# A change to a kernel

A Trainium2 kernel in raw Bass. Each change is traced through the code before it is run; then its result is given, and at the end why.

## The inputs

From the reference program:

~~~python
kernel_name = 'mk_cond_resid_d4_seqx_r4_373c39'
~~~

The reference program's inputs, by name, type and shape:

~~~text
x: float32 [8, 256, 512]
cond_2048: float32 [8, 512]
L0_cond_Wq: float32 [256, 256]
L0_cond_Wk: float32 [256, 256]
L0_cond_Wv: float32 [256, 256]
L0_cond_b: float32 [1]
L1_cond_Wq: float32 [256, 256]
L1_cond_Wo: float32 [256, 256]
L2_cond_W_ih: float32 [512, 1536]
L2_cond_W_hh: float32 [512, 1536]
L2_cond_b_ih: float32 [1536]
L2_cond_b_hh: float32 [1536]
L3_cond_rms_weight: float32 [512]
L3_cond_Wk: float32 [512, 512]
L3_cond_Wo: float32 [512, 512]
L3_cond_ln_gamma: float32 [512]
L3_cond_ln_beta: float32 [512]
~~~

## The kernel

This version passes the check below. Parts that the changes do not touch are left out, as marked.

~~~python
import concourse.bass as bass
from concourse import mybir
from contextlib import ExitStack
def attention_layers(nc, xT, xt_in, x, mask, wq0, wk0, wv0, b0, wq1, wo1, ident_in):
    fp32 = mybir.dt.float32
    f32r = mybir.dt.float32r
    ALU = mybir.AluOpType
    ACT = mybir.ActivationFunctionType
    AX = mybir.AxisListType
    P = 128
    B, T = x.shape[2], x.shape[3]
    CH = x.shape[1] * P
    KC = T // P
    NEG = 1e30
    DH = (16, 32)
    SCALE = (1.0 / 4.0, float(1.0 / 32.0 ** 0.5))
    HEADS = (CH // DH[0], CH // DH[1])
    UNITS = [(0, g) for g in range(4)] + [(1, g) for g in range(2)]
    NU = len(UNITS)
    SLOTS = NU * KC
    LAST0, LAST1 = 3, 5
    OFF = [0 if L == 0 else -1 for L, g in UNITS]
    PROD = (3 * DH[0], 3 * DH[1])
    MAXROWS = (PROD[0] + 3, PROD[1] + 1)
    ROWS = (MAXROWS[0] + 2, MAXROWS[1] + 2)
    with ExitStack() as ctx:
        def sb(name, shape, dt=fp32):
            return ctx.enter_context(nc.sbuf_tensor(name, shape, dt))
        def pb(name, shape, dt=fp32):
            return ctx.enter_context(nc.psum_tensor(name, shape, dt))
        def sem(name):
            return ctx.enter_context(nc.semaphore(name))
        def dram(name, shape, dt):
            return nc.dram_tensor(name, shape, dt, kind="Internal").ap()
        xin = sb("xin", [P, 2, T])
        x1 = sb("x1", [P, 2, T])
        w0 = sb("w0", [P, 3, 2, CH])
        w1 = sb("w1", [P, 2, 2, CH])
        ident = sb("ident", [P, P])
        ones = sb("ones", [P, 32])
        zero = sb("zero", [16, P])
        sel = sb("sel", [P, 4])
        K0 = sb("K0", [P, HEADS[0] // 2, T], f32r)
        Q0 = sb("Q0", [P, HEADS[0] // 2, T], f32r)
        K1 = sb("K1", [P, HEADS[1], T], f32r)
        Q1 = sb("Q1", [P, HEADS[1], T], f32r)
        SIDES = ("q0", "k0", "k1", "q1")
        hi = {s: sb(f"hi_{s}", [P, 2, T], f32r) for s in SIDES}
        lo = {s: sb(f"lo_{s}", [P, 2, T], f32r) for s in SIDES}
        va = sb("va", [P, KC, HEADS[0], 17])
        vb = sb("vb", [P, KC, CH])
        mbc = sb("mbc", [P, T])
        anyc = sb("anyc", [P, 1])
        mx = sb("mx", [P, NU, 16])
        nm = sb("nm", [16, 2, P])
        nmp = sb("nmp", [16, 2, 2, P], f32r)
        ident_r = sb("ident_r", [P, P], f32r)
        pr = sb("pr", [P, 2, 4, T])
        raw = sb("raw", [P, T])
        rawd = sb("rawd", [P, T])
        rd = sb("rd", [P, 16])
        yT = [sb(f"yT{L}", [P, KC, CH]) for L in range(2)]
        ctxs = sb("ctxs", [P, 2, T])
        m8, mb8, t8 = raw[0:B, :], rawd[0:B, :], ctxs[0:B, 0, :]
        any8, b8 = sb("any8", [B, 1]), sb("b8", [B, 1])
        rows8 = Q1[0:B]
        d_any = dram("d_any", [B, 1], fp32)
        d_rows = dram("d_rows", [B, 6, T], fp32)
        d_piece = {s: dram(f"d_{s}", [2, DH[int(s[1])], HEADS[int(s[1])], T], fp32) for s in SIDES}
        MX = [pb(f"MX{i}", [P, T]) for i in range(3)]
        ST = [pb(f"ST{i}", [P, T]) for i in range(3)]
        AV = pb("AV", [P, T])
        DN = pb("DN", [P, T])
        weights, const, masks_in, masks_out, xT_in = (sem(n) for n in ("weights", "const", "masks_in", "masks_out", "xT_in"))
        mx_mm, mx_red, mxT_mm, nm_row, nm_split = (sem(n) for n in ("mx_mm", "mx_red", "mxT_mm", "nm_row", "nm_split"))
        st_mm, exped, av_mm, raw_ev, rawd_ev = (sem(n) for n in ("st_mm", "exped", "av_mm", "raw_ev", "rawd_ev"))
        den_mm, fin_mm, rden, yn = (sem(n) for n in ("den_mm", "fin_mm", "rden", "yn"))
        proj_mm, hi_ev, lo_ev, q1_ev = (sem(n) for n in ("proj_mm", "hi_ev", "lo_ev", "q1_ev"))
        v_mm, v_ev, back_mm, x1_sum, ctx_ev, out_mm, xT_sum, y0_added = (sem(n) for n in (
            "v_mm", "v_ev", "back_mm", "x1_sum", "ctx_ev", "out_mm", "xT_sum", "y0_added"))
        xin_in, xres_in, mbc_in = (sem(n) for n in ("xin_in", "xres_in", "mbc_in"))
        nm_dma = [sem(f"nm_dma{w}") for w in range(NU)]
        stacked = [sem(f"stacked{w}") for w in range(NU)]
        STACK = [16 * (12 if L == 0 else 6) for L, g in UNITS]
        piece_out = {s: sem(f"piece_out_{s}") for s in SIDES}
        def there(b):
            return 0 <= b < B
        LEAD = 7
        def at_slot(s):
            w, kc = divmod(s, KC)
            (u, qb, o), = [(u, qb, OFF[u] + (1 if KC * u - LEAD + qb < 0 else 0))
                           for u in range(NU) for qb in range(KC) if (KC * u - LEAD + qb) % SLOTS == s]
            top = [("max", (u, qb, i), o) for i in range(4)]
            pw, pk = divmod((s - 1) % SLOTS, KC)
            st = [("score", (w, kc, i), OFF[w]) for i in range(4)]
            steps = [st[0], top[0], st[1], top[1], ("av", (pw, pk), OFF[pw] - (1 if s == 0 else 0))]
            if qb == 0:
                before = (u - 1) % NU
                t = KC * before - LEAD + KC
                steps.append(("maxT", (before,), OFF[before] + (1 if t < 0 else 0)))
            steps += [st[2], top[2], st[3], top[3]]
            if kc == 1:
                before = (w - 1) % NU
                o = OFF[before] - (1 if w == 0 else 0)
                if UNITS[before][0] == 1:
                    steps.append(("den", (before,), o))
                steps.append(("finish", (before,), o))
            extra = {0: [("proj", ("k1", 0), -1)], 1: [("proj", ("k1", 1), -1)],
                     2: [("proj", ("q0", 0), 1)], 3: [("proj", ("q0", 1), 1)],
                     4: [("proj", ("k0", 0), 1)], 5: [("proj", ("k0", 1), 1)],
                     6: [("back", (1, 0), -2), ("back", (1, 1), -2)], 7: [("out", (0,), -2)], 8: [("out", (1,), -2)],
                     9: [("values", (1, 0), -1)], 10: [("values", (1, 1), -1)],
                     18: [("back", (0, 0), 0), ("back", (0, 1), 0)],
                     19: [("values", (0, 0), 1)], 20: [("values", (0, 1), 1)]}
            return steps + extra.get(s, [])
        PLAN = [step for s in range(SLOTS) for step in at_slot(s)]
        ORDER = [(name, a, it + o) for it in range(-1, B + 2) for name, a, o in PLAN if there(it + o)]
        number = {}
        totals = {}
        for name, a, b in ORDER:
            kinds = [name]
            if name in ("back", "values"):
                kinds.append((name, a[0]))
            if name == "av" and a[1] == KC - 1:
                kinds.append("raw")
                if UNITS[a[0]][0] == 1:
                    kinds.append("rawd")
            for k in kinds:
                totals[k] = totals.get(k, 0) + 1
                number[k, a, b] = totals[k]
        def wait(eng, signal, kind, a, b, per=1):
            n = number.get((kind, a, b))
            if n is not None:
                eng.wait_ge(signal, n * per)
        def wait_count(eng, signal, n):
            if n > 0:
                eng.wait_ge(signal, n)
        def free(name, a):
            return {"max": (mx_red, "max"), "maxT": (nm_row, "maxT"), "den": (rden, "finish"), "finish": (yn, "finish"),
                    "proj": (lo_ev, "proj"), "values": (v_ev, "values"), "out": (xT_sum, "out"),
                    "back": ((x1_sum, ctx_ev)[a[0]], ("back", a[0])) if name == "back" else None}.get(name)
        class Walk:
            def __init__(self, eng):
                self.eng = eng
            def clear(self):
                if self.prior is not None:
                    signal, kind, a, b = self.prior
                    wait(self.eng, signal, kind, a, b)
            def run(self, handlers):
                users, bank = [None] * len(MX), 0
                for name, a, b in ORDER:
                    self.prior = self.bank = None
                    if free(name, a) is not None:
                        self.prior, self.bank = users[bank], MX[bank]
                        users[bank] = (*free(name, a), a, b)
                        bank = (bank + 1) % len(MX)
                    if name in handlers:
                        handlers[name](b, self.bank, *a)
        CONST = 7
        UNIT_AT = {number["maxT", (u,), b]: (u, b) for u in range(NU) for b in range(B)}
        def rows_sent(eng, n):
            if n > 0:
                u, b = UNIT_AT[n]
                eng.wait_ge(nm_dma[u], 32 * (b + 1))
        block = ctx.enter_context(nc.Block())
        @block.sync
        def _(sp):
            sp.dma_start(m8[:], mask).then_inc(masks_in, 16)
            sp.dma_start(b8[:], b0.rearrange("(a n) -> a n", a=1).to_broadcast([B, 1])).then_inc(masks_in, 16)
            for i, d in enumerate((wq0, wk0, wv0)):
                sp.dma_start(w0[:, i], d).then_inc(weights, 16)
            def load_in(b):
                if not there(b):
                    return
                wait(sp, v_mm, "values", (0, 1), b - 1)
                sp.dma_start(xin[:], x[:, :, b, :]).then_inc(xin_in, 16)
                wait(sp, lo_ev, "proj", ("q0", 1), b - 1)
                sp.dma_start(anyc[:], d_any[b:b + 1, :].to_broadcast([P, 1])).then_inc(xin_in, 16)
            for i, d in enumerate((wq1, wo1)):
                sp.dma_start(w1[:, i], d).then_inc(weights, 16)
            sp.dma_start(ident[:], ident_in).then_inc(weights, 16)
            sp.wait_ge(masks_out, 13)
            sp.dma_start(d_any, any8[:]).then_inc(masks_in, 16)
            sp.dma_start(d_rows, rows8[:, 0:6].bitcast(fp32)).then_inc(masks_in, 16)
            sp.wait_ge(masks_in, 64)
            load_in(0)
            def ones_rows(to, n):
                sp.dma_start(to.bitcast(fp32), d_rows[0:1, 5:6, :].to_broadcast([2, n, T])).then_inc(const, 16)
            for h in range(2):
                ones_rows(K0[64 * h + MAXROWS[0]:64 * h + ROWS[0], :, :], HEADS[0] // 2)
            ones_rows(K1[MAXROWS[1]:ROWS[1], :, :], HEADS[1])
            sp.dma_start(xT[:], xt_in).then_inc(xT_in, 16)
            sp.wait_ge(const, 48 + CONST)
            def pieces(b, s):
                for w in range(NU):
                    if UNITS[w][0] == int(s[1]) and there(b - 1):
                        sp.wait_ge(stacked[w], STACK[w] * b)
                for m in range(2):
                    if s == "q1":
                        sp.wait_ge(q1_ev, 2 * (b + 1))
                    else:
                        wait(sp, lo_ev, "proj", (s, m), b)
                    for j, half in enumerate((hi, lo)):
                        to = d_piece[s][j].rearrange("d (m h) t -> m h d t", m=2)[m]
                        sp.dma_start(to, half[s][:, m].bitcast(fp32)).then_inc(piece_out[s], 16)
            def stack(b, w):
                L, g = UNITS[w]
                qs, ks = (("q0", "k0"), ("q1", "k1"))[L]
                sp.wait_ge(piece_out[qs], 64 * (b + 1))
                sp.wait_ge(piece_out[ks], 64 * (b + 1))
                wait(sp, st_mm, "score", (w, KC - 1, 3), b - 1)
                n = DH[L]
                def put(to, src):
                    sp.dma_start(to.bitcast(fp32), src).then_inc(stacked[w], 16)
                qd, kd = (d_piece[s].rearrange("j d h t -> (j d) h t") for s in (qs, ks))
                if L == 0:
                    for h in range(2):
                        of = slice(4 * g + h, 4 * g + h + 3, 2)
                        at, pair = 64 * h, slice(2 * g, 2 * g + 2)
                        put(K0[at:at + 2 * n, pair, :], kd[:, of, :])
                        put(K0[at + 2 * n:at + 3 * n, pair, :], kd[0:n, of, :])
# ... lines 222 to 224 left out
                        put(Q0[at + 3 * n:at + 3 * n + 3, pair, :], d_rows[b:b + 1, 3:4, :].to_broadcast([3, 2, T]))
                else:
                    of = slice(4 * g, 4 * g + 4)
                    put(K1[0:2 * n, of, :], kd[:, of, :])
                    put(K1[2 * n:3 * n, of, :], kd[0:n, of, :])
                    put(Q1[0:n, of, :], qd[0:n, of, :])
                    put(Q1[n:3 * n, of, :], qd[:, of, :])
                    put(K1[3 * n:3 * n + 1, of, :], d_rows[b:b + 1, 0:1, :].to_broadcast([1, 4, T]))
                    put(Q1[3 * n:3 * n + 1, of, :], d_rows[b:b + 1, 4:5, :].to_broadcast([1, 4, T]))
            for it in range(-1, B + 1):
                if there(it - 1):
# ... lines 236 to 242 left out
                if there(it):
                    wait(sp, proj_mm, "proj", ("k1", 1), it - 1)
                    sp.dma_start(x1[:], x[:, :, it, :]).then_inc(xres_in, 16)
                if there(it + 1):
# ... lines 247 to 252 left out
        def _(pool):
# ... lines 254 to 259 left out
            def split_row(b, bank, u):
                L, g = UNITS[u]
                n = number["maxT", (u,), b]
                q = n % 2
                pool.wait_ge(nm_row, n)
                rows_sent(pool, n - 2)
                pool.tensor_tensor(nmp[:, q, 0], nm[:, q], zero[:], ALU.add).then_inc(nm_split, 1)
                pool.wait_ge(nm_split, 2 * n - 1)
                pool.tensor_tensor(nmp[:, q, 1], nm[:, q], nmp[:, q, 0].bitcast(fp32), ALU.subtract).then_inc(nm_split, 1)
                for j in range(2):
                    pool.wait_ge(nm_split, 2 * n - 1 + j)
                    if L == 0:
                        r = MAXROWS[0] + j
                        to = Q0[r:r + 65:64, 2 * g:2 * g + 2, :]
                    else:
                        r = MAXROWS[1] + j
                        to = Q1[r:r + 1, 4 * g:4 * g + 4, :]
                    pool.dma_start(to.rearrange("r h t -> r (h t)").bitcast(fp32), nmp[:, q, j].bitcast(fp32)).then_inc(nm_dma[u], 16)
            def proj(b, bank, s, m):
                if s == "k1" and m == 1:
                    pool.wait_ge(mbc_in, 16 * (b + 1))
                    wait(pool, lo_ev, "proj", ("k1", 1), b)
                    wait_count(pool, piece_out["q1"], 64 * b)
                    mb = mbc[:].rearrange("p (a t) -> p a t", a=1).to_broadcast([P, 2, T])
                    pool.tensor_tensor(hi["q1"][:], hi["k1"][:].bitcast(fp32), mb, ALU.mult).then_inc(q1_ev, 1)
                    pool.tensor_tensor(lo["q1"][:], lo["k1"][:].bitcast(fp32), mb, ALU.mult).then_inc(q1_ev, 1)
            def back(b, bank, L, m):
                if L == 0 and m == 0:
                    if b == 0:
                        pool.wait_ge(xT_in, 16)
                    wait(pool, yn, "finish", (LAST0,), b)
                    o = xT[:, :, :, b]
                    pool.tensor_tensor(o, o, yT[0][:], ALU.add).then_inc(y0_added, 1)
            pool.wait_ge(const, 48 + CONST)
            Walk(pool).run(dict(maxT=split_row, proj=proj, back=back))
        @block.vector
        def _(dve):
# ... lines 297 to 301 left out
            dve.tensor_scalar(mb8[:], m8[:], NEG, -NEG, ALU.mult, ALU.add).then_inc(mo, 1)
            dve.tensor_scalar(b8[:], b8[:], 1.0 / SCALE[0], None, ALU.mult).then_inc(mo, 1)
            dve.tensor_copy(rows8[:, 4], m8[:]).then_inc(mo, 1)
            dve.tensor_scalar(rows8[:, 5], m8[:], 0.0, 1.0, ALU.mult, ALU.add).then_inc(mo, 1)
# ... lines 306 to 312 left out
            dve.tensor_tensor(rows8[:, 2], t8[:], rows8[:, 1].bitcast(fp32), ALU.subtract).then_inc(mo, 4)
            def max_(b, bank, u, qb, i):
                wait(dve, mx_mm, "max", (u, qb, i), b)
                col = 8 * (i % 2) + 4 * (i // 2) + qb if UNITS[u][0] == 0 else 4 * i + qb
                dve.reduce_max(mx[:, u, col:col + 1], bank[:, :], AX.X).then_inc(mx_red, 1)
            def inverse(b, u, den):
                wait_count(dve, yn, number["finish", (u,), b] - 1)
                dve.reciprocal(rd[:].rearrange("p (q i) -> p q i", q=KC), den).then_inc(rden, 1)
            def den(b, bank, u):
                wait(dve, den_mm, "den", (u,), b)
                inverse(b, u, bank[:, 0:16].rearrange("p (q i) -> p q i", q=KC))
            def finish(b, bank, u):
                L, g = UNITS[u]
                dh = DH[L]
                y = bank[:, :].rearrange("p (q i d) -> p q i d", q=KC, i=4)
                wait(dve, fin_mm, "finish", (u,), b)
                if L == 0:
                    inverse(b, u, y[:, :, :, 16])
                wait(dve, rden, "finish", (u,), b)
                if u == 0 and there(b - 1):
                    dve.wait_ge(y0_added, b)
                o = yT[L][:, :, 4 * dh * g:4 * dh * (g + 1)].rearrange("p q (i d) -> p q i d", i=4)
                by = rd[:].rearrange("p (q i a) -> p q i a", q=KC, a=1).to_broadcast([P, KC, 4, dh])
                dve.tensor_tensor(o, y[:, :, :, 0:dh], by, ALU.mult).then_inc(yn, 1)
            def proj(b, bank, s, m):
                wait(dve, hi_ev, "proj", (s, m), b)
                wait_count(dve, piece_out[s], 64 * b)
                if s == "q0":
                    dve.scalar_tensor_tensor(lo[s][:, m], bank[:, :], anyc[:, 0:1], hi[s][:, m].bitcast(fp32), ALU.mult, ALU.subtract).then_inc(lo_ev, 1)
                else:
                    if s == "k1":
                        wait_count(dve, q1_ev, 2 * b)
                        wait(dve, v_mm, "values", (1, 1), b - 1)
                    dve.tensor_tensor(lo[s][:, m], bank[:, :], hi[s][:, m].bitcast(fp32), ALU.subtract).then_inc(lo_ev, 1)
            def back(b, bank, L, m):
                if L == 0:
                    dve.wait_ge(xres_in, 16 * (b + 1))
                    wait(dve, back_mm, "back", (0, m), b)
                    dve.tensor_tensor(x1[:, m], x1[:, m], bank[:, :], ALU.add).then_inc(x1_sum, 1)
            def out_(b, bank, m):
                wait(dve, out_mm, "out", (m,), b)
                dve.wait_ge(y0_added, b + 1)
                o = xT[:, 2 * m:2 * m + 2, :, b]
                dve.tensor_tensor(o, o, bank[:, :].rearrange("p (c o) -> p c o", c=2), ALU.add).then_inc(xT_sum, 1)
            dve.wait_ge(const, 48 + CONST)
            Walk(dve).run({"max": max_, "den": den, "finish": finish, "proj": proj, "back": back, "out": out_})
        @block.scalar
        def _(act):
            def score(b, bank, w, kc, i):
                n = number["score", (w, kc, i), b]
                wait_count(act, av_mm, number["av", (w, kc), b] - 2)
                act.wait_ge(st_mm, n)
                act.activation(pr[:, kc % 2, i], ST[n % 3][:, :], ACT.Exp, scale=SCALE[UNITS[w][0]]).then_inc(exped, 1)
            def av(b, bank, w, kc):
                if kc != KC - 1:
                    return
                wait_count(act, fin_mm, number["raw", (w, kc), b] - 1)
                wait(act, av_mm, "av", (w, kc), b)
                act.copy(raw[:], AV[:, :]).then_inc(raw_ev, 1)
                if UNITS[w][0] == 1:
                    act.copy(rawd[:], DN[:, :]).then_inc(rawd_ev, 1)
            def max_row(b, bank, u):
                n = number["maxT", (u,), b]
                act.wait_ge(mxT_mm, n)
                rows_sent(act, n - 2)
                act.activation(nm[:, n % 2], bank[0:16, 0:P], ACT.Copy, scale=-1.0).then_inc(nm_row, 1)
            def proj(b, bank, s, m):
                wait(act, proj_mm, "proj", (s, m), b)
                wait_count(act, piece_out[s], 64 * b)
                if s == "q0":
                    act.wait_ge(xin_in, 32 * (b + 1))
                    act.activation(hi[s][:, m], bank[:, :], ACT.Copy, scale=anyc[:, 0:1]).then_inc(hi_ev, 1)
                else:
                    if s == "k1":
                        wait_count(act, q1_ev, 2 * b)
                        wait(act, v_mm, "values", (1, 1), b - 1)
                    act.copy(hi[s][:, m], bank[:, :]).then_inc(hi_ev, 1)
            def values(b, bank, L, m):
                wait(act, v_mm, "values", (L, m), b)
                wait(act, av_mm, "av", ((LAST0, LAST1)[L], KC - 1), b - 1)
                o = (va[:, 2 * m:2 * m + 2, :, 0:16] if L == 0 else vb[:, 2 * m:2 * m + 2, :])
                i = bank[:, :].rearrange("p (k h d) -> p k h d", k=2, h=16) if L == 0 else bank[:, :].rearrange("p (k h) -> p k h", k=2)
                act.copy(o, i).then_inc(v_ev, 1)
            def back(b, bank, L, m):
                if L == 1:
                    wait(act, back_mm, "back", (1, m), b)
                    act.copy(ctxs[:, m], bank[:, :]).then_inc(ctx_ev, 1)
            act.wait_ge(const, 48 + CONST)
            Walk(act).run({"score": score, "av": av, "maxT": max_row, "proj": proj, "values": values, "back": back})
        @block.tensor
        def _(pe):
            def tok(c):
                return slice(c * P, (c + 1) * P)
            def head(L, g, i, n):
                if L == 0:
                    return slice(64 * (i % 2), 64 * (i % 2) + n), 2 * g + i // 2
                return slice(0, n), 4 * g + i
            def max_(b, bank, u, qb, i):
                L, g = UNITS[u]
                if qb == 0 and i == 0:
                    pe.wait_ge(stacked[u], STACK[u] * (b + 1))
                walk.clear()
                K, Q = ((K0, Q0), (K1, Q1))[L]
                r, h = head(L, g, i, MAXROWS[L])
                pe.matmul(bank[:, :], Q[r, h, tok(qb)], K[r, h, :], start=True, stop=True).then_inc(mx_mm, 1)
            def max_t(b, bank, u):
                wait(pe, mx_red, "max", (u, KC - 1, 3), b)
                walk.clear()
                pe.matmul(bank[0:16, 0:P], mx[:, u, :], ident[:], start=True, stop=True).then_inc(mxT_mm, 1)
            def score(b, bank, w, kc, i):
                L, g = UNITS[w]
                n = number["score", (w, kc, i), b]
                if kc == 0 and i == 0:
                    pe.wait_ge(nm_dma[w], 32 * (b + 1))
                wait_count(pe, exped, n - 3)
                K, Q = ((K0, Q0), (K1, Q1))[L]
                r, h = head(L, g, i, ROWS[L])
                pe.matmul(ST[n % 3][:, :], K[r, h, tok(kc)], Q[r, h, :], start=True, stop=True).then_inc(st_mm, 1)
            def av(b, bank, w, kc):
                L, g = UNITS[w]
                if kc == 0:
                    wait_count(pe, raw_ev, number["raw", (w, KC - 1), b] - 1)
                    if L == 1:
                        wait_count(pe, rawd_ev, number["rawd", (w, KC - 1), b] - 1)
                    wait(pe, v_ev, "values", (L, 1), b)
                wait(pe, exped, "score", (w, kc, 3), b)
                for i in range(4):
                    h = 4 * g + i
                    r = slice(32 * i, 32 * i + (17 if L == 0 else 32))
                    v = va[:, kc, h, :] if L == 0 else vb[:, kc, 32 * h:32 * h + 32]
                    last = pe.matmul(AV[r, :], v, pr[:, kc % 2, i, :], start=kc == 0, stop=kc == KC - 1)
                if L == 1:
                    for i in range(4):
                        last = pe.matmul(DN[32 * i:32 * i + 32, :], ones[:], pr[:, kc % 2, i, :], start=kc == 0, stop=kc == KC - 1)
                last.then_inc(av_mm, 1)
            def den(b, bank, u):
                wait(pe, rawd_ev, "rawd", (u, KC - 1), b)
                walk.clear()
                for qb in range(KC):
                    last = pe.matmul(bank[:, 4 * qb:4 * qb + 4], rawd[:, tok(qb)], sel[:], start=True, stop=True)
                last.then_inc(den_mm, 1)
            def finish(b, bank, u):
                wait(pe, raw_ev, "raw", (u, KC - 1), b)
                walk.clear()
                for qb in range(KC):
                    last = pe.transpose(bank[:, tok(qb)], raw[:, tok(qb)], ident[:])
                last.then_inc(fin_mm, 1)
            def proj(b, bank, s, m):
                w_, src = (w1[:, 0], x1) if s == "k1" else (w0[:, 0 if s == "q0" else 1], xin)
                if s == "k1":
                    wait(pe, x1_sum, ("back", 0), (0, 1), b)
                else:
                    pe.wait_ge(xin_in, 32 * (b + 1))
                walk.clear()
                for k in range(2):
                    last = pe.matmul(bank[:, :], w_[:, k, m * P:(m + 1) * P], src[:, k, :], start=k == 0, stop=k == 1)
                last.then_inc(proj_mm, 1)
            def values(b, bank, L, m):
                if L == 1:
                    wait(pe, lo_ev, "proj", ("k1", 1), b)
                walk.clear()
                for h in range(2):
                    if L == 0:
                        for k in range(2):
                            last = pe.matmul(bank[:, h * CH:(h + 1) * CH], xin[:, k, tok(2 * m + h)], w0[:, 2, k, :], start=k == 0, stop=k == 1)
                    else:
                        for k in range(2):
                            for half in (hi, lo):
                                last = pe.matmul(bank[:, h * CH + k * P:h * CH + (k + 1) * P], half["k1"][:, k, tok(2 * m + h)], ident_r[:],
                                                 start=half is hi, stop=half is lo)
                last.then_inc(v_mm, 1)
            def back(b, bank, L, m):
                wait(pe, yn, "finish", ((LAST0, LAST1)[L],), b)
                walk.clear()
                for qb in range(KC):
                    last = pe.transpose(bank[:, tok(qb)], yT[L][:, qb, m * P:(m + 1) * P], ident[:])
                last.then_inc(back_mm, 1)
            def out_(b, bank, m):
                wait(pe, ctx_ev, ("back", 1), (1, 1), b)
                walk.clear()
                for h in range(2):
                    for k in range(2):
                        last = pe.matmul(bank[:, h * CH:(h + 1) * CH], ctxs[:, k, tok(2 * m + h)], w1[:, 1, k, :], start=k == 0, stop=k == 1)
                last.then_inc(out_mm, 1)
            pe.wait_ge(weights, 96)
            pe.wait_ge(const, 48 + CONST)
            walk = Walk(pe)
            walk.run({"max": max_, "maxT": max_t, "score": score, "av": av, "den": den, "finish": finish, "proj": proj,
                      "values": values, "back": back, "out": out_})
def recurrent_and_last_layer(nc, xT, cond, w_ih, w_hh, b_ih, b_hh, wk, wo, rowc, cols, ident_in, out):
    fp32 = mybir.dt.float32
    ALU = mybir.AluOpType
    ACT = mybir.ActivationFunctionType
    AX = mybir.AxisListType
    P, C, T, B = xT.shape
    D = P * C
    GATES = 3
    TB = 64
    NB = 8
    RMS_EPS = 1e-6
    with ExitStack() as ctx:
        def sb(name, shape, dt=fp32):
            return ctx.enter_context(nc.sbuf_tensor(name, shape, dt))
        def pb(name, shape, dt=fp32):
            return ctx.enter_context(nc.psum_tensor(name, shape, dt))
        def sem(name):
            return ctx.enter_context(nc.semaphore(name))
        x2v = xT[:, :, :, :].rearrange("p c (i u) b -> p c i u b", u=2)
        giz = sb("giz", [P, 2, C, B])
        identz = sb("identz", [P, P])
        hT = sb("hT", [P, 2, C, B])
        bT = sb("bT", [P, 2, GATES * C])
        bsum = sb("bsum", [P, GATES * C])
        rbias = sb("rbias", [P, 2, 2, C, B])
        trn = sb("trn", [P, GATES, P])
        tr = [trn[:, g, :].rearrange("p (c m) -> p c m", c=C)[:, :, 0:B] for g in range(GATES)]
        pre = sb("pre", [P, GATES, C, B])
        act = sb("act", [P, GATES, C, B])
        tmp = sb("tmp", [P, 3, C, B])
        ps = [pb(f"gate{g}", [P, 512]) for g in range(GATES)]
        pg = [pb(f"pg{g}", [P, 512]) for g in range(4)]
        (s_ld, s_init, s_chain, s_rb, s_gi_mm, s_gi_ev, s_h, s_acc, s_giz) = (
            sem(n) for n in ("gru_loaded", "gates_cleared", "step_product", "bias_gated", "gi_products",
                             "gi_ready", "state_ready", "state_added", "giz_ready"))
        s_ps = [sem(f"gate_products{g}") for g in range(GATES)]
        s_tr = [sem(f"gate_turned{g}") for g in range(GATES)]
        s_pre = [sem(f"gate_summed{g}") for g in range(GATES)]
        s_act = [sem(f"gate_ready{g}") for g in range(GATES)]
        R, Z, N = 0, 1, 2
        NLD = 16 * 6
        MT = GATES * C
        gru = ctx.enter_context(ExitStack())
        giT = gru.enter_context(nc.sbuf_tensor("giT", [P, T + 2, GATES * C * B], fp32))
        whh = gru.enter_context(nc.sbuf_tensor("whh", [P, C, GATES * D], fp32))
        gi4 = giT[:, :, :].rearrange("p t (g c b) -> p t g c b", g=GATES, c=C)
        gi2 = giT[:, :, :].rearrange("p (i u) (g c b) -> p i u g c b", u=2, g=GATES, c=C)
        with nc.sbuf_tensor("wih", [P, C, GATES * D], fp32) as wih, nc.Block() as block:
            @block.sync
            def _(sp):
                sp.dma_start(wih[:], w_ih).then_inc(s_ld, 16)
                sp.dma_start(bT[:, 0], b_ih).then_inc(s_ld, 16)
                sp.dma_start(bT[:, 1], b_hh).then_inc(s_ld, 16)
                sp.dma_start(hT[:, 0], cond).then_inc(s_ld, 16)
                sp.dma_start(whh[:], w_hh).then_inc(s_ld, 16)
                sp.dma_start(identz[:], ident_in).then_inc(s_ld, 16)
# ... lines 558 to 573 left out
            def _(dve):
# ... lines 575 to 582 left out
                with dve.Fori(0, T // 2) as i:
                    for u in range(2):
                        t = i * 2
                        now = t + (u + 1)
                        h0, h1 = hT[:, u, :, :], hT[:, 1 - u, :, :]
                        def gi(g):
                            return gi2[:, bass.ds(i, 1), u, g, :, :].rearrange("p i c b -> p (i c) b")
                        dve.wait_ge(s_ps[R], now)
                        dve.transpose(trn[:, R, :], ps[R][:, 0:P]).then_inc(s_tr[R], 1)
# ... lines 592 to 603 left out
                        dve.wait_ge(s_act[N], now)
                        dve.tensor_tensor(tmp[:, 1], h0, act[:, N], ALU.subtract).then_inc(s_chain, 1)
                        dve.wait_ge(s_chain, t * 3 + (3 * u + 2))
                        dve.wait_ge(s_act[Z], now)
                        dve.tensor_tensor(tmp[:, 2], tmp[:, 1], act[:, Z], ALU.mult).then_inc(s_chain, 1)
                        dve.wait_ge(s_chain, t * 3 + (3 * u + 3))
                        dve.wait_ge(s_acc, t + (u + 1))
                        dve.tensor_tensor(h1, tmp[:, 2], act[:, N], ALU.add).then_inc(s_h, 1)
            @block.scalar
            def _(a):
# ... lines 614 to 634 left out
            def _(pe):
# ... lines 636 to 646 left out
                with pe.Fori(0, T // 2) as i:
                    for u in range(2):
# ... lines 649 to 652 left out
                        for c in range(C):
                            for j in range(4):
                                pe.matmul(ps[Z][32 * j:32 * j + B, 32 * c:32 * c + 32], giz[:, u, c, :], identz[:, 32 * j:32 * j + 32], start=c == 0, stop=False)
                        if u == 1:
                            pe.wait_ge(s_h, t + 1)
                        else:
                            pe.wait_ge(s_acc, t + 1)
                        for g in (R, N, Z):
                            for c in range(C):
                                for j in range(4):
                                    o = g * D + P * j
                                    last = pe.matmul(ps[g][32 * j:32 * j + B, 0:P], hT[:, u, c, :], whh[:, c, o:o + P],
                                                     start=c == 0 and g != Z, stop=c == C - 1)
                            last.then_inc(s_ps[g], 1)
        gru.close()
# ... lines 668 to 672 left out
        keys = sb("keys", [64, D]); kq = sb("kq", [64, D])
        st = sb("stt", [64, 8])
        row = sb("row", [1, 8, 64])
        attb = sb("attb", [P, NB * B])
# ... lines 677 to 679 left out
        xa = sb("xa", [P, 2, C, W5]); sq = sb("sq", [P, 2, C, W5]); rs = sb("rs", [P, 2, W5])
        f_ld, f_v, f_pe, f_a, f_p = (sem(n) for n in ("last_loaded", "vector_steps", "tensor_steps", "scalar_steps", "normed_added"))
        f_x, f_mu, f_c, f_sq, f_var, f_sd, f_rs, f_n, f_gb = (sem(n) for n in (
            "shifted", "mean_ready", "centred", "squared", "variance_ready", "deviation_ready", "inverse_ready", "scaled", "gained"))
        f_o2 = [sem(f"written{i}") for i in range(2)]
        KP, BP, MU, VA = ps[0], ps[1], pg[0:2], pg[2:4]
        with nc.Block() as block:
            @block.sync
            def _(sp):
                sp.dma_start(wkT[:], wk).then_inc(f_ld, 16)
                sp.dma_start(woT[:], wo).then_inc(f_ld, 16)
                sp.dma_start(ident[:], ident_in).then_inc(f_ld, 16)
                for i in range(2):
                    sp.dma_start(rw[:, i, :], rowc[i:i + 1, :].to_broadcast([64, D])).then_inc(f_ld, 16)
                sp.dma_start(colv[:], cols).then_inc(f_ld, 16)
                for blk in range(4):
                    sp.wait_ge(f_p, blk + 1)
                    sp.dma_start(out[:, :, TB * blk:TB * (blk + 1), :].rearrange("p c t b -> p c (t b)"), sq[:, blk % 2]).then_inc(f_o2[blk % 2], 16)
                for q in f_o2:
                    sp.wait_ge(q, 32)
            @block.vector
            def _(dve):
                k = [0]
                def link(ins):
                    k[0] += 1
                    ins.then_inc(f_v, 1)
                    dve.wait_ge(f_v, k[0])
# ... lines 707 to 715 left out
                link(dve.tensor_tensor(kq[:], keys[:], keys[:], ALU.mult))
                link(dve.reduce_sum(st[:, 0:1], kq[:], AX.X))
                link(dve.tensor_scalar(st[:, 1:2], st[:, 0:1], 1.0 / D, RMS_EPS, ALU.mult, ALU.add))
                dve.wait_ge(f_a, 1)
                link(dve.reciprocal(st[:, 3:4], st[:, 2:3]))
                link(dve.tensor_scalar(kq[:], keys[:], st[:, 3:4], None, ALU.mult))
                link(dve.tensor_tensor(keys[:], kq[:], rw[:, 0, :], ALU.mult))
                link(dve.tensor_tensor(kq[:], keys[:], rw[:, 1, :], ALU.mult))
                link(dve.reduce_sum(st[:, 4:5], kq[:], AX.X))
                V_SCORE = k[0]
                dve.wait_ge(f_pe, 2)
# ... lines 727 to 747 left out
                def centre(blk):
                    h = blk % 2
                    dve.wait_ge(f_mu, blk + 1)
                    for c in range(C):
                        dve.scalar_tensor_tensor(xa[:, h, c], MU[h][:, :], -1.0 / D, xa[:, h, c], ALU.mult, ALU.add).then_inc(f_c, 1)
                def shift(blk):
                    h = blk % 2
                    if blk >= 2:
                        dve.wait_ge(f_gb, 4 * (blk - 1))
                    for c in range(C):
                        dve.tensor_tensor(xa[:, h, c].rearrange("p (t b) -> p t b", b=B), xT[:, c, TB * blk:TB * (blk + 1), :],
                                          pj[:, c:c + 1, :].to_broadcast([P, TB, B]), ALU.add).then_inc(f_x, 1)
                def scale(blk):
                    h = blk % 2
                    dve.wait_ge(f_sd, blk + 1)
                    dve.reciprocal(rs[:, h], rs[:, h]).then_inc(f_rs, 1)
                    dve.wait_ge(f_rs, blk + 1)
                    dve.wait_ge(f_c, 4 * blk + 4)
                    for c in range(C):
                        dve.tensor_tensor(xa[:, h, c], xa[:, h, c], rs[:, h], ALU.mult).then_inc(f_n, 1)
# ... lines 768 to 774 left out
            def _(pe):
# ... lines 776 to 780 left out
                pe.wait_ge(f_v, 14)
                pe.matmul(BP[0:1, 0:64], st[:, 4:5], ident[0:64, 0:64], start=True, stop=True).then_inc(f_pe, 1)
                pe.wait_ge(f_v, 20)
                pe.matmul(KP[:, 0:64], ones[0:1, :], row[0:1, 6, :], start=True, stop=True).then_inc(f_pe, 1)
                pe.wait_ge(f_v, 29)
                for m in range(C):
# ... lines 787 to 789 left out
                def mean(blk):
                    h = blk % 2
                    pe.wait_ge(f_x, 4 * blk + 4)
                    if blk >= 2:
                        pe.wait_ge(f_c, 4 * (blk - 1))
                    for c in range(C):
                        last = pe.matmul(MU[h][:, :], ones[:], xa[:, h, c], start=c == 0, stop=c == C - 1)
                    last.then_inc(f_mu, 1)
                def var(blk):
                    h = blk % 2
                    pe.wait_ge(f_sq, 4 * blk + 4)
                    if blk >= 2:
                        pe.wait_ge(f_sd, blk - 1)
                    for c in range(C):
                        last = pe.matmul(VA[h][:, :], ones[:], sq[:, h, c], start=c == 0, stop=c == C - 1)
                    last.then_inc(f_var, 1)
# ... lines 806 to 809 left out
            def _(a):
                a.wait_ge(f_v, 9)
                a.activation(st[:, 2:3], st[:, 1:2], ACT.Sqrt).then_inc(f_a, 1)
                a.wait_ge(f_v, 17)
                a.activation(row[0:1, 3, :], row[0:1, 2, :], ACT.Exp).then_inc(f_a, 1)
# ... lines 815 to 829 left out
            def _(pool):
                for blk in range(4):
                    h = blk % 2
                    pool.wait_ge(f_gb, 4 * blk + 4)
                    pool.tensor_tensor(sq[:, h], sq[:, h], xT[:, :, TB * blk:TB * (blk + 1), :].rearrange("p c t b -> p c (t b)"), ALU.add).then_inc(f_p, 1)
def gru_inputs(v, np):
    f = lambda w: w.reshape(4, 4, 32, -1).transpose(0, 2, 1, 3).reshape(128, 4, -1)
    cp = lambda w: w.reshape(w.shape[0], -1, 4, 4, 32).transpose(0, 1, 3, 2, 4).reshape(w.shape)
    bt = lambda b: b.reshape(3, 4, 4, 32).transpose(1, 3, 0, 2).reshape(128, 12)
    col = lambda b: b.reshape(4, 4, 32).transpose(0, 2, 1).reshape(128, 4)
    return dict(cond=f(v['cond_2048'].T), w_ih=f(cp(v['L2_cond_W_ih'])), w_hh=f(v['L2_cond_W_hh']),
                b_ih=bt(v['L2_cond_b_ih']), b_hh=bt(v['L2_cond_b_hh']),
                wk=f(v['L3_cond_Wk'].T), wo=f(cp(v['L3_cond_Wo'].T)),
                rowc=np.stack([v['L3_cond_rms_weight'], v['cond_2048'][1]]),
                cols=np.stack([col(v['L3_cond_ln_gamma']), col(v['L3_cond_ln_beta'])], axis=1), ident=np.eye(128, dtype=np.float32))
ATTENTION = ("xt", "x", "mask", "wq0", "wk0", "wv0", "b0", "wq1", "wo1", "ident")
RECURRENT = ("cond", "w_ih", "w_hh", "b_ih", "b_hh", "wk", "wo", "rowc", "cols", "ident")
def build(nc, d, out):
    B, T, D = 8, 256, 512
    with nc.sbuf_tensor("xT", [128, D // 128, T, B], mybir.dt.float32) as xT:
        attention_layers(nc, xT, *(d[n] for n in ATTENTION))
        recurrent_and_last_layer(nc, xT, *(d[n] for n in RECURRENT), out)
def kernel(**inputs):
# ... lines 853 to 855 left out
    from concourse.bass_utils import run_bass_kernel_spmd as _run
    nc = _bacc.Bacc("TRN2", target_bir_lowering=False, num_devices=1)
    v = {k: _np.asarray(a) for k, a in inputs.items()}
    wt = lambda a: a.T.reshape(2, 128, 256).transpose(1, 0, 2)
# ... lines 860 to 865 left out
    for name, a in ins.items():
        a = _np.ascontiguousarray(a)
        arrays[f"in_{name}_dram"] = a
        d[name] = nc.dram_tensor(f"in_{name}_dram", a.shape, _mybir.dt.from_np(a.dtype), kind="ExternalInput").ap()
    out = nc.dram_tensor("out_0_dram", (128, 4, 256, 8), _mybir.dt.float32, kind="ExternalOutput").ap()
    build(nc, d, out)
    r = _run(nc, [arrays], core_ids=[0])
    y = r.results[0]["out_0_dram"]
    return y.reshape(4, 32, 4, 256, 8).transpose(4, 3, 0, 2, 1).reshape(8, 256, 512)
~~~

## The check

Each version is built for the chip and then run in the instruction-level simulator with its race detector on. The run must end, and the outputs must be finite and agree with the reference within bounds. A version can fail by a data race, a semaphore race, a deadlock, NaN or inf, wrong values, a read of memory that it has not written, or a refusal by the build. The simulator fills memory that was never written with NaN and refuses most reads of bytes that still belong to an earlier tile. The race detector takes semaphore waits and drains, with what follows from them, as order. Queue order serves between TensorE's matmuls and transposes, except in the row-tile case below; on another engine it does not order a compute instruction's write after an earlier compute instruction's read, whatever the distance. It also counts as data races, when nothing orders them, two engines on one PSUM bank and 32-partition quadrant, reads included; two matmuls from different row tiles of one tiling mode into one bank and quadrant; and two Pool instructions in which different Q7 cores both read or both write the same 16 partitions, the cores being counted from each operand's start partition. A wait on an engine's compute instruction covers its earlier compute instructions. Most reads of SBUF or PSUM bytes last written under another tensor's name are refused, padding included.

## Change 1, to the kernel above

~~~diff
--- before.py
+++ after.py
@@ -73,6 +73,7 @@
         DN = pb("DN", [P, T])
         weights, const, masks_in, masks_out, xT_in = (sem(n) for n in ("weights", "const", "masks_in", "masks_out", "xT_in"))
         mx_mm, mx_red, mxT_mm, nm_row, nm_split = (sem(n) for n in ("mx_mm", "mx_red", "mxT_mm", "nm_row", "nm_split"))
+        max_half, score_half = (sem(n) for n in ("max_half", "score_half"))
         st_mm, exped, av_mm, raw_ev, rawd_ev = (sem(n) for n in ("st_mm", "exped", "av_mm", "raw_ev", "rawd_ev"))
         den_mm, fin_mm, rden, yn = (sem(n) for n in ("den_mm", "fin_mm", "rden", "yn"))
         proj_mm, hi_ev, lo_ev, q1_ev = (sem(n) for n in ("proj_mm", "hi_ev", "lo_ev", "q1_ev"))
@@ -86,6 +87,13 @@
         def there(b):
             return 0 <= b < B
         LEAD = 7
+        def four(st, top, Ls, Lt):
+            (s0, s1), (t0, t1) = st, top
+            h0, h1, g0, g1 = ((name + "_part", a, o) for name, a, o in (s0, s1, t0, t1))
+            return {(0, 0): [s0, s1, t0, t1],
+                    (0, 1): [s0, g0, g1, s1, t0, t1],
+                    (1, 0): [t0, h0, h1, t1, s0, s1],
+                    (1, 1): [h1, h0, g1, g0, s0, s1, t0, t1]}[Ls, Lt]
         def at_slot(s):
             w, kc = divmod(s, KC)
             (u, qb, o), = [(u, qb, OFF[u] + (1 if KC * u - LEAD + qb < 0 else 0))
@@ -93,12 +101,13 @@
             top = [("max", (u, qb, i), o) for i in range(4)]
             pw, pk = divmod((s - 1) % SLOTS, KC)
             st = [("score", (w, kc, i), OFF[w]) for i in range(4)]
-            steps = [st[0], top[0], st[1], top[1], ("av", (pw, pk), OFF[pw] - (1 if s == 0 else 0))]
+            Ls, Lt = UNITS[w][0], UNITS[u][0]
+            steps = four(st[0:2], top[0:2], Ls, Lt) + [("av", (pw, pk), OFF[pw] - (1 if s == 0 else 0))]
             if qb == 0:
                 before = (u - 1) % NU
                 t = KC * before - LEAD + KC
                 steps.append(("maxT", (before,), OFF[before] + (1 if t < 0 else 0)))
-            steps += [st[2], top[2], st[3], top[3]]
+            steps += four(st[2:4], top[2:4], Ls, Lt)
             if kc == 1:
                 before = (w - 1) % NU
                 o = OFF[before] - (1 if w == 0 else 0)
@@ -136,7 +145,7 @@
             if n > 0:
                 eng.wait_ge(signal, n)
         def free(name, a):
-            return {"max": (mx_red, "max"), "maxT": (nm_row, "maxT"), "den": (rden, "finish"), "finish": (yn, "finish"),
+            return {"max": (mx_red, "max"), "max_part": (mx_red, "max"), "maxT": (nm_row, "maxT"), "den": (rden, "finish"), "finish": (yn, "finish"),
                     "proj": (lo_ev, "proj"), "values": (v_ev, "values"), "out": (xT_sum, "out"),
                     "back": ((x1_sum, ctx_ev)[a[0]], ("back", a[0])) if name == "back" else None}.get(name)
         class Walk:
@@ -147,13 +156,17 @@
                     signal, kind, a, b = self.prior
                     wait(self.eng, signal, kind, a, b)
             def run(self, handlers):
-                users, bank = [None] * len(MX), 0
+                users, bank, begun = [None] * len(MX), 0, {}
                 for name, a, b in ORDER:
                     self.prior = self.bank = None
-                    if free(name, a) is not None:
+                    if name == "max" and (a, b) in begun:
+                        self.bank = begun.pop((a, b))
+                    elif free(name, a) is not None:
                         self.prior, self.bank = users[bank], MX[bank]
                         users[bank] = (*free(name, a), a, b)
                         bank = (bank + 1) % len(MX)
+                        if name == "max_part":
+                            begun[a, b] = self.bank
                     if name in handlers:
                         handlers[name](b, self.bank, *a)
         CONST = 7
@@ -406,28 +419,49 @@
             def head(L, g, i, n):
                 if L == 0:
                     return slice(64 * (i % 2), 64 * (i % 2) + n), 2 * g + i // 2
-                return slice(0, n), 4 * g + i
+                return (slice(0, 64), slice(64, n))[i % 2], 4 * g + i
+            def other(i, n):
+                return (slice(64, n), slice(0, 64))[i % 2]
+            def max_part(b, bank, u, qb, i):
+                if qb == 0:
+                    pe.wait_ge(stacked[u], STACK[u] * (b + 1))
+                walk.clear()
+                r, h = other(i, MAXROWS[1]), 4 * UNITS[u][1] + i
+                pe.matmul(bank[:, :], Q1[r, h, tok(qb)], K1[r, h, :], start=True, stop=False).then_inc(max_half, 1)
             def max_(b, bank, u, qb, i):
                 L, g = UNITS[u]
-                if qb == 0 and i == 0:
-                    pe.wait_ge(stacked[u], STACK[u] * (b + 1))
-                walk.clear()
+                if L == 0:
+                    if qb == 0 and i == 0:
+                        pe.wait_ge(stacked[u], STACK[u] * (b + 1))
+                    walk.clear()
+                else:
+                    wait(pe, max_half, "max_part", (u, qb, i), b)
                 K, Q = ((K0, Q0), (K1, Q1))[L]
                 r, h = head(L, g, i, MAXROWS[L])
-                pe.matmul(bank[:, :], Q[r, h, tok(qb)], K[r, h, :], start=True, stop=True).then_inc(mx_mm, 1)
+                pe.matmul(bank[:, :], Q[r, h, tok(qb)], K[r, h, :], start=L == 0, stop=True).then_inc(mx_mm, 1)
             def max_t(b, bank, u):
                 wait(pe, mx_red, "max", (u, KC - 1, 3), b)
                 walk.clear()
                 pe.matmul(bank[0:16, 0:P], mx[:, u, :], ident[:], start=True, stop=True).then_inc(mxT_mm, 1)
+            def score_part(b, bank, w, kc, i):
+                n = number["score", (w, kc, i), b]
+                if kc == 0:
+                    pe.wait_ge(nm_dma[w], 32 * (b + 1))
+                wait_count(pe, exped, n - 3)
+                r, h = other(i, ROWS[1]), 4 * UNITS[w][1] + i
+                pe.matmul(ST[n % 3][:, :], K1[r, h, tok(kc)], Q1[r, h, :], start=True, stop=False).then_inc(score_half, 1)
             def score(b, bank, w, kc, i):
                 L, g = UNITS[w]
                 n = number["score", (w, kc, i), b]
-                if kc == 0 and i == 0:
-                    pe.wait_ge(nm_dma[w], 32 * (b + 1))
-                wait_count(pe, exped, n - 3)
+                if L == 0:
+                    if kc == 0 and i == 0:
+                        pe.wait_ge(nm_dma[w], 32 * (b + 1))
+                    wait_count(pe, exped, n - 3)
+                else:
+                    wait(pe, score_half, "score_part", (w, kc, i), b)
                 K, Q = ((K0, Q0), (K1, Q1))[L]
                 r, h = head(L, g, i, ROWS[L])
-                pe.matmul(ST[n % 3][:, :], K[r, h, tok(kc)], Q[r, h, :], start=True, stop=True).then_inc(st_mm, 1)
+                pe.matmul(ST[n % 3][:, :], K[r, h, tok(kc)], Q[r, h, :], start=L == 0, stop=True).then_inc(st_mm, 1)
             def av(b, bank, w, kc):
                 L, g = UNITS[w]
                 if kc == 0:
@@ -497,7 +531,7 @@
             pe.wait_ge(weights, 96)
             pe.wait_ge(const, 48 + CONST)
             walk = Walk(pe)
-            walk.run({"max": max_, "maxT": max_t, "score": score, "av": av, "den": den, "finish": finish, "proj": proj,
+            walk.run({"max_part": max_part, "max": max_, "maxT": max_t, "score_part": score_part, "score": score, "av": av, "den": den, "finish": finish, "proj": proj,
                       "values": values, "back": back, "out": out_})
 def recurrent_and_last_layer(nc, xT, cond, w_ih, w_hh, b_ih, b_hh, wk, wo, rowc, cols, ident_in, out):
     fp32 = mybir.dt.float32
~~~

### Trace

1. Hunks in order.
- Two semaphores, `max_half` and `score_half`.
- `four(...)`: orders a pair of scores and a pair of maxes for each combination of layers `Ls`, `Lt`, adding `score_part` and `max_part` steps for layer 1.
- `at_slot`: uses `four` before and after the av/maxT steps.
- `free`: gives `max_part` an MX bank released by `(mx_red, "max")`.
- `Walk.run`: `begun` carries the bank from `max_part` to its `max`.
- PE handlers: layer 1 products on K1/Q1 rows 0:97 (max) and 0:99 (score) become two accumulating matmuls, rows 0:64 and 64:n, into one MX or ST bank. The stacked, nm_dma, exped and clear waits move to the part.
- `walk.run` of PE registers the two handlers.

2. Rows. MAXROWS[1] = 3*32+1 = 97 and ROWS[1] = 99. `head` gives 0:64 for even i and 64:n for odd i; `other` gives the complement. Even i: part 64:97, main 0:64. Odd i: part 0:64, main 64:97. Each row is contracted once. The starts are 0 and 64 with 33, 35 or 64 rows. Start partitions 0/32/64/96 are what the Trainium skill's TensorE page allows; 33 and 35 rows from 64 stay inside a 64-row tile. Both operands take the same `r`, so their partitions match. Legal.

3. Were all rows written? K1 rows 0:96 and 96 come from `put`, and 97:99 from `ones_rows(K1[MAXROWS[1]:ROWS[1]...])`. Q1 rows 0:96 and 96 come from `put`, and 97 and 98 from split_row. The max never reads 97. No new bytes are read.

4. Does each layer 1 main have a part in front of it? Key (0,1): s0, g0, g1, s1, t0, t1. Key (1,0): t0, h0, h1, t1, s0, s1. Key (1,1): h1, h0, g1, g0, s0, s1, t0, t1. Each layer 1 score follows its h and each layer 1 max its g. A part copies a and o from its main, so `there(it + o)` keeps or drops both. Layer 0 never gets a part, and its handlers keep start=True through `start=L == 0`.

5. Two row tiles write one bank: is that ordered? Queue order does not serve across row tiles of one tiling mode in one bank and quadrant. The main runs `wait(pe, max_half, "max_part", (u, qb, i), b)`, whose count comes from `number` for that exact part. First trip of (1,1): g1 is count 1 and g0 is count 2. t0 waits for max_half >= 2, t1 for >= 1. The increment sits on the matmul itself, so it marks completion. Scores are the same: h1 count 1, h0 count 2, s0 waits 2, s1 waits 1. In (0,1), g0 = k and g1 = k+1; t0 waits k, t1 waits k+1. Could g1's increment meet t0's wait before g0 finishes? The TensorE page has matmuls complete in program order even when row tiles overlap, and all increments are from PE. Ordered.

6. Accumulation bits. The part has start=True and stop=False; the main has start=False. Each MX and ST tensor is [P, 512] fp32, one whole bank. Does another start=True reach that bank in between? In (1,1) the intermediates use different MX banks (g1, g0 take two of three) and different ST banks (n%3 for two consecutive n). Neither av (AV, DN) nor maxT falls inside a `four`, since it is placed between whole quartets. The group stays intact.

7. Bank agreement between engines. Pool, DVE, ACT and PE each run `Walk.run` over the same ORDER, so `max_part` advances the rotation in all four. At `max`, `begun.pop((a, b))` returns the bank of that part. With banks X, Y: g1 gets X and g0 gets Y; t0 then uses Y and t1 uses X, and DVE's `max_` gets the same objects. A layer 0 max is not in `begun` and takes the elif. Keys cannot collide: popped once, and unique by (a, b).

8. Is a bank free when the part writes? `walk.clear()` in `max_part` waits for the prior user, for example mx_red at the number of that max. In the handler for a layer 1 main, prior is None and no clear is called, which is right because the part already owns the bank. A later user waits on mx_red for `("max", a, b)`, which is the reduction after the main. That covers the reader and also both row-tile writers, since DVE waited on mx_mm.

9. Could a clear wait on a max that PE has not issued? At most two parts are open in a quartet, and the rotation has three banks. g1 and g0 meet users from before this quartet, at most one pair back, whose t0 and t1 are issued. With maxT between quartets, its user is released by ACT's nm_row at an earlier ORDER entry. No circular wait there.

10. ST banks. For (1,1) with s0 = n: h1 targets (n+1)%3 and waits exped >= n-2; h0 targets n%3 and waits >= n-3. Scores n-2 and n-1 belong to the previous quartet and are issued. ACT's exp for n-2 needs `av_mm` at its av number minus 2, an av issued about one slot earlier. At the start n-3 <= 0 is skipped by wait_count. In the middle, e.g. n = 101: h1 writes ST[0], last used by score 99, and waits exped 99. Correct. The wait also orders a row tile change between users of the ST bank, since exp 99 waited on st_mm 99.

11. Moved input waits. `max_part` with qb == 0 waits stacked[u] for every i, including i=1 which now comes first in (1,1). `score_part` with kc == 0 waits nm_dma[w] >= 32(b+1) for each i. The repeated waits see unchanged full values until the next batch. Layer 0 keeps i == 0, and s0/t0 still precede s1/t1 in every key.

12. Does the reordering stall SP, Pool, DVE or ACT? Their steps keep the same relative order: scores, maxes, av and maxT among their own kinds. Only PE's interleave changes, within a quartet. In (0,1), g0 waits stacked[u] before s1; previously top[0] waited there as well. stack(b,w) needs st_mm of batch b-1, whose score slots lie well before the max lead of 7. Part of the SP schedule is left out; nothing printed makes it depend on a score inside the same quartet.

13. Overwrite of K1/Q1 by the next batch. `stack` waits st_mm for `("score", (w, 3, 3))` of b-1. Every h of that unit precedes that main, and a wait covers earlier instructions; h3 is additionally waited by s3. The maxes precede scores and were reduced before nm existed. Closed.

14. Values. The mask row 96 and max rows 97, 98 sit in the same half, 64:99. The other half adds only finite products of rows 0:64. For an unmasked query, a masked key stays near -1e30 and exp gives 0. The fp32 sum is merely regrouped, a rounding change.

15. Python and resources. `four` unpacks four tuples; `free` handles `score_part` as None. ORDER and `number` are built before the handlers run. This block has about 52 semaphores, below the 256 on the core, of which some are reserved. SBUF and PSUM do not grow.

16. Weighing. No fault was found. The riskiest new access is the layer 1 main matmul accumulating from another row tile into the part's bank; the `max_half` and `score_half` waits close it, with `begun` keeping the bank. The residue is in unprinted SP lines and in the checker's view of row-tile increments. The forecast is a pass.

Verdict before the run: it passes the check (chance of passing: 88 in 100).

### Result

The version passed the check. It also gave the right result on a Trainium2 chip.

## Why change 1 passed

A near version failed with a data race:

~~~text
PsumBankConflict: PSUM bank conflict (core 0): PE WRITE(MX1) and the earlier PE WRITE(MX1) both use PSUM bank 1, partitions 0-31, and nothing orders them: the earlier instruction is PE instruction #405 and engine PE is only synchronized with PE instructions through #402. PSUM collision: two Tensor Engine matmuls from different row tiles (stationary operands at SBUF partitions 64 and 0, tiling mode 64x128) write the same PSUM bank quadrant (partitions 0-127 and 0-127) without ordering. The PE array runs different row tiles of one tiling mode concurrently; on trn2 this is NRT error 1004 (PSUM_COLLISION) at 4 or more fp32 columns per matmul and silently wrong sums at 1-2 columns.
[cut]
~~~

From that version to this one:

~~~diff
--- before.py
+++ after.py
@@ -74,4 +74,5 @@
         weights, const, masks_in, masks_out, xT_in = (sem(n) for n in ("weights", "const", "masks_in", "masks_out", "xT_in"))
         mx_mm, mx_red, mxT_mm, nm_row, nm_split = (sem(n) for n in ("mx_mm", "mx_red", "mxT_mm", "nm_row", "nm_split"))
+        max_half, score_half = (sem(n) for n in ("max_half", "score_half"))
         st_mm, exped, av_mm, raw_ev, rawd_ev = (sem(n) for n in ("st_mm", "exped", "av_mm", "raw_ev", "rawd_ev"))
         den_mm, fin_mm, rden, yn = (sem(n) for n in ("den_mm", "fin_mm", "rden", "yn"))
@@ -427,5 +428,5 @@
                 walk.clear()
                 r, h = other(i, MAXROWS[1]), 4 * UNITS[u][1] + i
-                pe.matmul(bank[:, :], Q1[r, h, tok(qb)], K1[r, h, :], start=True, stop=False)
+                pe.matmul(bank[:, :], Q1[r, h, tok(qb)], K1[r, h, :], start=True, stop=False).then_inc(max_half, 1)
             def max_(b, bank, u, qb, i):
                 L, g = UNITS[u]
@@ -434,4 +435,6 @@
                         pe.wait_ge(stacked[u], STACK[u] * (b + 1))
                     walk.clear()
+                else:
+                    wait(pe, max_half, "max_part", (u, qb, i), b)
                 K, Q = ((K0, Q0), (K1, Q1))[L]
                 r, h = head(L, g, i, MAXROWS[L])
@@ -447,5 +450,5 @@
                 wait_count(pe, exped, n - 3)
                 r, h = other(i, ROWS[1]), 4 * UNITS[w][1] + i
-                pe.matmul(ST[n % 3][:, :], K1[r, h, tok(kc)], Q1[r, h, :], start=True, stop=False)
+                pe.matmul(ST[n % 3][:, :], K1[r, h, tok(kc)], Q1[r, h, :], start=True, stop=False).then_inc(score_half, 1)
             def score(b, bank, w, kc, i):
                 L, g = UNITS[w]
@@ -455,4 +458,6 @@
                         pe.wait_ge(nm_dma[w], 32 * (b + 1))
                     wait_count(pe, exped, n - 3)
+                else:
+                    wait(pe, score_half, "score_part", (w, kc, i), b)
                 K, Q = ((K0, Q0), (K1, Q1))[L]
                 r, h = head(L, g, i, ROWS[L])
~~~

For layer 1, one contraction is split into rows 0:64 and 64:n. `max_part` and `max_` are therefore matmuls from different row tiles into the same MX bank, and the score pair does the same in ST. TensorE queue order does not order writes from different row tiles of one tiling mode into one PSUM bank and quadrant; this rule is in the check and the message, and the PSUM page reports error 1004 or wrong sums for it.

What keeps the order is `.then_inc(max_half, 1)` on the part and `wait(pe, max_half, "max_part", (u, qb, i), b)` before the main matmul. `score_half` does the same for scores.

The near version has the same schedule without these increments and waits. It failed on two PE writes of MX1 with stationary operands at partitions 64 and 0: the earlier was PE #405, and PE was synchronized only through #402. The pair is likely a `max_part` and its `max_`. The message names no ST bank, so a conflict on the score side alone is not run.

The sum survives because the main has `start=L == 0`, no other start reaches that bank in between, and `begun.pop((a, b))` gives every engine that runs `Walk.run` the part's bank. `walk.clear()` or `wait_count(pe, exped, n - 3)` protects the previous user of the bank before the part writes.

The trace in hindsight. The forecast was right. Step 5 decided it, with steps 6 to 8 on bank ownership.
Step 5, "g1 is count 1 and g0 is count 2": (1,1) occurs only at slot 16, after 28 max parts, so they are 29 and 30; the score counts 1 and 2 hold.
Step 9, "at most one pair back": with three banks and no other allocation between, the first part's prior user is two pairs back.
Step 10, "n = 101: h1 writes ST[0]": score 101 is layer 0; the first layer 1 score is 129, so h1 writes ST[1] after exp 127.
Step 11, "i=1 which now comes first in (1,1)", said of the stacked wait: there qb is 3; layer 1 qb 0 falls in (0,1), i=0 first.
Step 12 rested partly on left-out SP lines; the pass settles that doubt.

To carry over. When one matmul is split into accumulating matmuls on different row tiles, check that the second waits on an increment attached to the first, and that no other start or bank user comes between them.
